# A change to a kernel

A Trainium2 kernel in Tile for eight cores. Each change is traced through the code before it is run; then its result is given, and at the end why.

## The inputs

From the reference program:

~~~python
kernel_name = 'mk_xattn_ffn_d2_seqx_r4_c03969'
~~~

The reference program's inputs, by name, type and shape, before any split over the cores:

~~~text
x: bfloat16 [64, 128, 256]
ctx_1024: bfloat16 [64, 128, 256]
L0_xattn_igate_w: bfloat16 [4, 768]
L0_xattn_igate_b: bfloat16 [4]
L0_xattn_fgate_w: bfloat16 [4, 768]
L0_xattn_fgate_b: bfloat16 [4]
L0_xattn_out_w: bfloat16 [256]
L0_ffn_weight: bfloat16 [256, 256]
L1_xattn_Wq: bfloat16 [256, 256]
L1_xattn_Wkv: bfloat16 [256, 512]
L1_ffn_w_gate: bfloat16 [1024, 256]
L1_ffn_w_up: bfloat16 [1024, 256]
L1_ffn_w_down: bfloat16 [256, 1024]
~~~

## The kernel

This version passes the check below.

~~~python
import itertools
from concourse import mybir
from concourse.libnrt import get_dma_mask_from_physical, logical_to_physical_core_id
A = mybir.AluOpType
F = mybir.ActivationFunctionType
X = mybir.AxisListType
ET = mybir.EngineType
BF = mybir.dt.bfloat16
F32 = mybir.dt.float32
F16 = mybir.dt.float16
NB = 8
S = 128
E = 256
NH = 4
DH = 64
INNER = 1024
LN_EPS = 1e-5
NEG = -1.0e30
R16 = 1536.0
ORDER = (
    12, 14, 0, 14, 0, 12, 15, 14, 13, 0, 13, 1, 0, 1, 0, 14, 1, 16, 1, 14, 0, 16, 0, 0,
    1, 3, 0, 3, 0, 16, 1, 2, 1, 1, 0, 0, 3, 1, 1, 2, 0, 1, 3, 1, 2, 1, 0, 3,
    1, 15, 2, 0, 3, 15, 15, 1, 0, 3, 3, 16, 1, 0, 15, 0, 15, 2, 3, 1, 15, 0, 3, 2,
    1, 0, 15, 3, 0, 3, 2, 2, 1, 0, 3, 16, 1, 16, 2, 2, 0, 3, 1, 1, 16, 3, 15, 0,
    16, 1, 0, 3, 0, 1, 0, 2, 2, 3, 1, 0, 3, 1, 0, 2, 1, 3, 0, 0, 16, 16, 2, 1,
    0, 3, 1, 2, 1, 1, 3, 0, 3, 2, 0, 1, 2, 2, 0, 1, 3, 0, 1, 0, 0, 2, 2, 3,
    0, 2, 1, 2, 3, 0, 0, 0, 1, 1, 0, 0, 1, 2, 3, 0, 2, 3, 1, 2, 2, 0, 3, 1,
    1, 1, 0, 0, 0, 0, 3, 2, 3, 3, 2, 1, 1, 2, 3, 3, 2, 2, 3, 0, 2, 1, 0, 3,
    2, 3, 3, 1, 4, 2, 1, 1, 1, 1, 4, 4, 2, 3, 1, 3, 3, 3, 3, 2, 2, 4, 5, 3,
    3, 2, 1, 5, 3, 5, 4, 6, 3, 2, 6, 4, 6, 3, 3, 3, 3, 2, 2, 2, 4, 5, 7, 2,
    2, 4, 3, 6, 4, 3, 7, 4, 2, 7, 4, 10, 6, 4, 2, 5, 10, 10, 6, 2, 2, 2, 2, 5,
    6, 7, 4, 6, 2, 11, 10, 2, 6, 5, 9, 4, 6, 5, 10, 6, 11, 11, 7, 10, 6, 5, 7, 10,
    11, 9, 9, 6, 10, 5, 11, 10, 6, 5, 10, 10, 11, 9, 8, 5, 10, 5, 11, 7, 9, 11, 10, 5,
    9, 7, 11, 9, 8, 8, 10, 9, 11, 11, 8, 9, 11, 7, 9, 9, 11, 9, 8, 7, 9, 8, 11, 8,
    8, 7, 9, 8, 7, 8, 8, 7, 8, 8, 7, 8,
)
BANKS = (
    0, 7, 2, 4, 7, 0, 6, 5, 4, 2, 6, 4, 0, 2, 0, 4, 6, 0, 5, 4, 6, 1, 2, 6, 4, 5, 3, 2, 5, 4, 7, 6,
    5, 7, 4, 6, 6, 7, 5, 4, 7, 6, 7, 6, 5, 4, 0, 2, 7, 6, 5, 0, 4, 6, 2, 0, 4, 7, 6, 2, 7, 0, 4, 7,
    6, 0, 6, 2, 7, 4, 6, 0, 7, 6, 5, 4, 2, 5, 4, 5, 0, 4, 7, 6, 5, 4, 7, 6, 5, 7, 6, 7,
)
NT = 0
PW = 4
QF = 1e-5 / 127.0
R8 = 192.0
def input_shard_spec():
    shard = (("core_a", "core_b", "hbm"), None, None)
    rows = (("core_a", "core_b", "hbm"), None)
    return {"x": shard, "ctx_1024": shard, "L1_ffn_w_gate": rows, "L1_ffn_w_up": rows,
            "L1_ffn_w_down": (None, ("core_a", "core_b", "hbm"))}
def _phys(arm, rank):
    base = arm.logical - arm.logical % 8
    return logical_to_physical_core_id(base + rank, arm.node_id_4, trn_type="TRN2")
def _mask(arm, src, dst):
    return get_dma_mask_from_physical(_phys(arm, src), _phys(arm, dst))
def kernel(tc, ins, outs):
    nc = tc.nc
    V, AC, PL, PE, SP = nc.vector, nc.scalar, nc.gpsimd, nc.tensor, nc.sync
    with tc.sbuf_pool(name="sb", bufs=1) as sb, tc.psum_pool(name="ps", bufs=1) as pp:
        def T(name, shape, dt=BF):
            return sb.tile(shape, dt, name=name)
        def R(tag, shape, dt=BF, bufs=2):
            return sb.tile(shape, dt, name=tag, tag=tag, bufs=bufs)
        wide, narrow = itertools.cycle((0, 2, 4)), itertools.cycle((6, 7))
        place = []
        def bank(n):
            if place:
                return place.pop()
            return next(wide if n == 2 else narrow)
        def ptile(shape, dt, name, n):
            return pp.tile(shape, dt, name=name, offset=2048 * bank(n))
        def mm2(name="mm2", dt=F32):
            return ptile([128, 2, 512], dt, name, 2)
        def tp(name="tp", dt=BF):
            return ptile([128, 4, 128], dt, name, 1)
        def sm(shape, name="sm", dt=F32):
            return ptile(shape, dt, name, 1)
        x = T("x", [128, NB, E])
        c = T("c", [128, NB, E])
        xr = ins["x"].rearrange("b s e -> s b e")
        cr = ins["ctx_1024"].rearrange("b s e -> s b e")
        AC.dma_start(out=c[:, 0:4], in_=cr[:, 0:4])
        SP.dma_start(out=x[:, 0:4], in_=xr[:, 0:4])
        AC.dma_start(out=c[:, 4:8], in_=cr[:, 4:8])
        SP.dma_start(out=x[:, 4:8], in_=xr[:, 4:8])
        AC.preload_act_table_set("natural_log_exp_and_others")
        gw = T("gw", [8, 3 * E])
        SP.dma_start(out=gw[0:4], in_=ins["L0_xattn_igate_w"][:, :])
        SP.dma_start(out=gw[4:8], in_=ins["L0_xattn_fgate_w"][:, :])
        gb = T("gb", [1, 2, NH])
        for j, nm in enumerate(("L0_xattn_igate_b", "L0_xattn_fgate_b")):
            SP.dma_start(out=gb[:, j], in_=ins[nm][:].rearrange("(o h) -> o h", o=1))
        wf = T("wf", [128, 2, E])
        SP.dma_start(out=wf[:], in_=ins["L0_ffn_weight"].rearrange("(k p) i -> p k i", p=128))
        wl = T("wl", [128, 3, 2, 128])
        SP.dma_start(out=wl[:, 0].rearrange("p k i -> p (k i)"), in_=ins["L1_ffn_w_gate"][:, :])
        SP.dma_start(out=wl[:, 1].rearrange("p k i -> p (k i)"), in_=ins["L1_ffn_w_up"][:, :])
        SP.dma_start(out=wl[:, 2], in_=ins["L1_ffn_w_down"].rearrange("(k p) i -> p k i", p=128))
        wq = T("wq", [128, 2, E])
        SP.dma_start(out=wq[:], in_=ins["L1_xattn_Wq"].rearrange("(k p) i -> p k i", p=128))
        wkv = T("wkv", [128, 2, 2 * E])
        SP.dma_start(out=wkv[:], in_=ins["L1_xattn_Wkv"].rearrange("(k p) i -> p k i", p=128))
        wo = T("wo", [128, E])
        SP.dma_start(out=wo[:], in_=ins["L0_xattn_out_w"][:].rearrange("(o e) -> o e", o=1).broadcast_to([128, E]))
        idb = T("idb", [128, 128])
        PL.memset(idb[:], 0.0)
        PL.affine_select(idb[:], idb[:], pattern=[[-1, 128]], compare_op=A.not_equal,
                         fill=1.0, base=0, channel_multiplier=1)
        id32 = T("id32", [128, 128], F32)
        idh = T("idh", [128, 128], F16)
        V.tensor_copy(idh[:], idb[:])
        cm = T("cm", [128, 128])
        V.memset(cm[:], 0.0)
        PL.affine_select(cm[:], cm[:], pattern=[[1, 128]], compare_op=A.is_ge,
                         fill=NEG, base=0, channel_multiplier=-1)
        ind = T("ind", [128, 32])
        V.memset(ind[64:128], 0.0)
        indm = T("indm", [128, 32])
        cen = T("cen", [128, 128])
        V.memset(cen[:], 0.0)
        V.memset(cen[0:64, 0:64], -1.0 / DH)
        V.memset(cen[64:128, 64:128], -1.0 / DH)
        ones32 = T("ones32", [128, 128], F32)
        PL.memset(ones32[:], 1.0)
        oneb = T("oneb", [128, 128])
        PL.memset(oneb[:], 1.0)
        va = T("va", [128, NB, NH, DH + 1])
        PL.memset(va[:, :, :, DH:DH + 1], 1.0)
        wfa = T("wfa", [128, 2, E])
        kTa = T("kTa", [128, 2, NB, S])
        vv = T("vv", [128, NB, E])
        def rsqrt(dst, src, scale, bias):
            AC.activation(dst, src, F.Ln, scale=scale, bias=bias)
            return AC.activation(dst, dst, F.Exp, scale=-0.5)
        def transpose_in(src, ident):
            t = tp(dt=src.dtype)
            for k in range(2):
                for b in range(2):
                    PE.transpose(t[:, k * 2 + b], src[:, b, k * 128:(k + 1) * 128], ident[:])
            return t[:].rearrange("p (k b) s -> p k b s", k=2)
        def a_copy(dst, src):
            AC.activation(dst, src, F.Copy)
        q = T("q", [128, NB, E])
        qT = T("qT", [128, 2, NB, S])
        cT = T("cT", [128, 2, NB, S])
        e8 = T("e8", [128, 32], F32)
        asp = T("asp", [128, 128])
        PL.memset(asp[64:128], 0.0)
        msp = T("msp", [128, 128])
        PL.memset(msp[64:128], 0.0)
        wsc = T("wsc", [128, 4], F32)
        wiv = T("wiv", [128, 4], F32)
        wsn = T("wsn", [128, 4], F32)
        asum = T("asum", [128, 4], F32)
        alls = T("alls", [128, 8, 4], F32)
        mine = T("mine", [128, 3 * E])
        allw = T("allw", [128, 8, 3 * E])
        w1 = T("w1", [128, E])
        mhalf = T("mhalf", [128, 2], F32)
        PL.memset(mhalf[:], -0.5)
        half = T("half", [128, 2], F32)
        PL.memset(half[:], 0.5)
        exps, lns = [], []
        def powr(dst, src, scale):
            PL.tensor_scalar(dst, src, scale, LN_EPS, A.mult, A.add)
            PL.tensor_tensor(dst, dst, mhalf[:], A.pow)
        x1 = T("x1", [128, NB, E])
        x2 = T("x2", [128, NB, E])
        x3 = T("x3", [128, NB, E], F32)
        xqT = T("xqT", [128, 2, NB, S])
        sgx = T("sgx", [128, NB], F32)
        sux = T("sux", [128, NB], F32)
        wqT = T("wqT", [128, 2, 2, 128])
        wkT = T("wkT", [128, 2, 2, 128])
        def prologue():
            V.tensor_copy(id32[:], idb[:])
            V.tensor_copy(ind[0:32], idb[0:32, 0:32])
            V.tensor_copy(ind[32:64], idb[32:64, 32:64])
            V.tensor_tensor(cen[:], cen[:], idb[:], A.add)
            V.tensor_scalar(indm[:], ind[:], -1.0, None, A.mult)
            mvs, rss = [], []
            for g in range(2):
                st = T(f"st{g}", [128, 4, 6], F32)
                mv = T(f"mv{g}", [128, 4, 2], F32)
                rs = T(f"rs{g}", [128, 4], F32)
                for i in range(4):
                    V.bn_stats(st[:, i], x[:, 4 * g + i])
                for i in range(4):
                    V.bn_aggr(mv[:, i], st[:, i])
                if g == 1:
                    rsqrt(rss[0][:], mvs[0][:, :, 1], 1.0, LN_EPS)
                for h in range(2):
                    sl = slice(4 * g + 2 * h, 4 * g + 2 * h + 2)
                    a_copy(cT[:, :, sl], transpose_in(c[:, sl], idb))
                mvs.append(mv)
                rss.append(rs)
            rsqrt(rss[1][:], mvs[1][:, :, 1], 1.0, LN_EPS)
            gt = sm([128, 6, 8], "gt", BF)
            for k in range(6):
                PE.transpose(gt[:, k], gw[:, k * 128:(k + 1) * 128], idb[0:8, 0:8])
            gts = T("gts", [128, 6, 8], F32)
            gwt = T("gwt", [128, 4, 8])
            a_copy(gts[:], gt[:])
            gps_ = mm2("gps")
            gps = gps_[:, 0, 0:64].rearrange("p (j b h) -> p j b h", j=2, b=NB)
            for j in range(2):
                PE.matmul(gps[:, j], lhsT=oneb[0:1], rhs=gb[:, j].unsqueeze(1).broadcast_to([1, NB, NH]),
                          start=(j == 0), stop=False, skip_group_check=True)
            def gate_part(ks, bs):
                for k in ks:
                    for b in bs:
                        src = cT[:, k - 2, b] if k >= 2 else qT[:, k, b]
                        PE.matmul(gps[:, :, b], lhsT=src, rhs=gwt[:, k].rearrange("p (j h) -> p j h", j=2),
                                  start=False, stop=(b == NB - 1 and k == 1), skip_group_check=True)
            for b in range(NB):
                V.tensor_scalar(q[:, b], x[:, b], mvs[b // 4][:, b % 4, 0:1], rss[b // 4][:, b % 4:b % 4 + 1],
                                A.subtract, A.mult)
                if b == 3:
                    V.tensor_copy(gwt[:, 0:2], gts[:, 0:2])
                    V.tensor_tensor(gwt[:, 2:4], gts[:, 2:4], gts[:, 4:6], A.add)
            for pr in range(4):
                sl = slice(2 * pr, 2 * pr + 2)
                tq = tp() if pr % 2 else ptile([128, 4, 512], BF, "tq", 2)[:, :, 0:128]
                for k in range(2):
                    for i in range(2):
                        PE.transpose(tq[:, 2 * k + i], q[:, 2 * pr + i, k * 128:(k + 1) * 128], idb[:])
                (a_copy if pr < 2 else V.tensor_copy)(qT[:, :, sl], tq[:].rearrange("p (k b) s -> p k b s", k=2) if pr % 2 else tq.rearrange("p (k b) s -> p k b s", k=2))
                if pr == 1:
                    gate_part((2, 3), range(NB))
            gate_part((0, 1), range(NB))
            jk = T("jk", [128, 512])
            for j, f in enumerate((wf[:].rearrange("p a b -> p (a b)"),) + tuple(
                    wl[:, k].rearrange("p a b -> p (a b)") for k in range(3))):
                AC.activation(jk[:, 0:f.shape[1]], f, F.Abs, accum_out=asum[:, j:j + 1])
            gsb = T("gsb", [128, 64], F32)
            V.tensor_copy(gsb[:], gps_[:, 0, 0:64])
            gp = mm2("gp")[0:64, 0, 0:128]
            PE.transpose(gp, gsb[:], id32[:])
            fab = T("fab", [32, 128], F32)
            AC.activation(fab[:], gp[32:64], F.Abs)
            AC.activation(fab[:], fab[:], F.Exp, scale=-1.0)
            AC.activation(fab[:], fab[:], F.Ln, bias=1.0)
            fmn = T("fmn", [32, 128], F32)
            V.tensor_scalar(fmn[:], gp[32:64], 0.0, None, A.min)
            V.tensor_copy(wqT[:], transpose_in(wq[:], idb))
            V.tensor_copy(wkT[:], transpose_in(wkv[:, :, 0:E], idb))
            for _ in centred_values(0):
                pass
            cs = T("cs", [32, 129], F32)
            V.memset(cs[:, 0:1], 0.0)
            V.tensor_tensor_scan(cs[:, 1:129], fmn[:], fab[:], 0.0, A.add, A.subtract)
            al = T("al", [32, 128], F32)
            V.tensor_tensor(al[:], gp[0:32], cs[:, 0:128], A.subtract)
            mx = T("mx", [32, 128], F32)
            V.tensor_tensor_scan(mx[:], al[:], al[:], -3.0e38, A.max, A.max)
            a_copy(asp[0:32], al[:])
            kv = keys_values()
            next(kv)
            V.tensor_tensor(asp[32:64], al[:], asp[0:32], A.subtract)
            V.tensor_copy(msp[0:32], mx[:])
            V.tensor_tensor(msp[32:64], mx[:], msp[0:32], A.subtract)
            en = T("en", [32, 128], F32)
            V.tensor_tensor(en[:], cs[:, 1:129], mx[:], A.add)
            V.tensor_scalar(en[:], en[:], -1.0, 25.0, A.mult, A.min)
            AC.activation(en[:], en[:], F.Exp)
            return en, kv
        def thresholds(en):
            ent = sm([128, 32], "ent")
            PE.transpose(ent[:], en[:], id32[0:32, 0:32])
            yield
            AC.activation(e8[:], ent[:], F.Copy, scale=8.0, bias=8.0e-8)
        def centred_values(h):
            vp = mm2("vc")
            vv4 = vp[:].rearrange("p i (b j d) -> p (i b) j d", b=2, j=2)
            for b in range(4):
                for j in range(2):
                    PE.matmul(vv4[:, b, j], lhsT=cT[:, j, 4 * h + b], rhs=cen[:], start=True, stop=True)
            yield
            a_copy(va[:, 4 * h:4 * h + 4, :, 0:DH], vp[:].rearrange("p i (b h d) -> p (i b) h d", b=2, h=NH))
        def ternary(f, j):
            V.tensor_scalar(f, f, wiv[:, j:j + 1], R8, A.mult, A.add)
            V.tensor_scalar(f, f, R8 + 1.0, R8 - 1.0, A.min, A.max)
        def linear0_weights():
            tot = sm([128, 1], "tot")
            PE.matmul(tot[:], lhsT=ones32[:], rhs=asum[:, 0:1], start=True, stop=True)
            yield
            V.tensor_scalar(wsc[:, 0:1], tot[:], 1.0 / (E * E), 1e-5, A.mult, A.max)
            V.reciprocal(wiv[:, 0:1], wsc[:, 0:1])
            ternary(wf[:].rearrange("p a b -> p (a b)"), 0)
            yield
            wfm = T("wfm", [128, 2], F32)
            V.tensor_reduce(wfm[:], wf[:], axis=X.X, op=A.add)
            V.tensor_scalar(wfm[:], wfm[:], 1.0 / E, None, A.mult)
            for k in range(2):
                V.tensor_scalar(wf[:, k], wf[:, k], wfm[:, k:k + 1], wsc[:, 0:1], A.subtract, A.mult)
            yield
            t = transpose_in(wf[:], idb)
            yield
            V.tensor_copy(wfa[:].rearrange("p k (a o) -> p k a o", a=2), t)
        def mlp_weights(cc):
            cc.wait_inc(cc.sems[0], 16, acquire=[alls[:]])
            tot = sm([128, 8, 4], "tot2")
            PE.matmul(tot[:].rearrange("p r j -> p (r j)"), lhsT=ones32[:],
                      rhs=alls[:].rearrange("p r j -> p (r j)"), start=True, stop=True)
            yield
            wts_ = T("wts_", [128, 3], F32)
            V.tensor_reduce(wts_[:], tot[:, :, 1:4].rearrange("p r j -> p j r"), axis=X.X, op=A.add)
            V.tensor_scalar(wsc[:, 1:4], wts_[:], 1.0 / (E * INNER), 1e-5, A.mult, A.max)
            V.reciprocal(wiv[:, 1:4], wsc[:, 1:4])
            PL.tensor_scalar(wsn[:, 1:3], wsc[:, 1:3], QF, 1.0, A.mult, A.mult)
            PL.tensor_scalar(wsn[:, 3:4], wsc[:, 3:4], 1.0 / 127.0, 1.0, A.mult, A.mult)
            yield
            for k in range(3):
                ternary(wl[:, k].rearrange("p a b -> p (a b)"), k + 1)
            yield
            for k in range(3):
                t = tp()
                for i in range(2):
                    PE.transpose(t[:, i], wl[:, k, i], idb[:])
                yield
                V.tensor_scalar(mine[:, k * E:(k + 1) * E], t[:, 0:2].rearrange("p a b -> p (a b)"), -R8, None, A.add)
                yield
            cc.remote_dma_broadcast_einops(allw[:], mine[:], remote_sem=cc.sems[1], repeat="R p f -> S p R f")
            cc.wait_inc(cc.sems[1], 16, acquire=[allw[:]])
        def keys_values():
            gq = mm2("gq")
            g32 = T("g32", [128, 2, E], F32)
            gsum = T("gsum", [128, 2], F32)
            gT = T("gT", [128, 2, E])
            for j in range(2):
                for k in range(2):
                    PE.matmul(gq[:, j, 0:E], lhsT=wkT[:, k, j], rhs=wqT[:, k].rearrange("p a b -> p (a b)"),
                              start=(k == 0), stop=(k == 1))
                AC.activation(g32[:, j], gq[:, j, 0:E], F.Copy, scale=1.0 / 16.0, accum_out=gsum[:, j:j + 1])
            yield
            V.tensor_scalar(gsum[:], gsum[:], -1.0 / E, None, A.mult)
            for j in range(2):
                V.tensor_scalar(gT[:, j], g32[:, j], gsum[:, j:j + 1], None, A.add)
            yield
            for h in range(2):
                vp = mm2("vp")
                vpv = vp[:].rearrange("p i (b e) -> p (i b) e", b=2)
                for i in range(4):
                    for j in range(2):
                        PE.matmul(vpv[:, i], lhsT=cT[:, j, 4 * h + i], rhs=wkv[:, j, E:2 * E],
                                  start=(j == 0), stop=(j == 1))
                yield
                a_copy(vv[:, 4 * h:4 * h + 4], vpv)
                yield
            for i in range(2):
                kp = mm2("kp")
                for hf in range(2):
                    for j in range(2):
                        PE.matmul(kp[:, hf], lhsT=gT[:, j, i * 128:(i + 1) * 128],
                                  rhs=cT[:, j, 4 * hf:4 * hf + 4].rearrange("p b s -> p (b s)"),
                                  start=(j == 0), stop=(j == 1))
                yield
                a_copy(kTa[:, i], kp[:].rearrange("p a (b s) -> p (a b) s", b=4))
                yield
        def sequence_pair(pr):
            bs = (2 * pr, 2 * pr + 1)
            sl = slice(2 * pr, 2 * pr + 2)
            def W(tag, shape, dt=BF):
                return R(tag, shape, dt, bufs=3 if tag in ("r_de", "r_cc", "r_xc") else 4)
            qk = mm2("qk")
            for r in range(2):
                for i, b in enumerate(bs):
                    for j in range(2):
                        PE.matmul(qk[:, r, i * 256 + j * 128:i * 256 + (j + 1) * 128],
                                  lhsT=cT[64 * r:64 * r + 64, j, b], rhs=qT[64 * r:64 * r + 64, j, b],
                                  start=True, stop=True)
            yield
            dd = mm2("dd")
            for i in range(2):
                for r in range(2):
                    PE.matmul(dd[:, r, i * 256:(i + 1) * 256].rearrange("p (j s) -> p j s", j=2), lhsT=idb[:],
                              rhs=cm[:].unsqueeze(1).broadcast_to([128, 2, 128]),
                              start=(i == 0), stop=False, skip_group_check=True)
            for m in range(2):
                if m == 1:
                    yield
                for i, b in enumerate(bs):
                    for j in range(2):
                        for r in range(2):
                            row = 4 * b + 2 * j + r
                            o1 = dd[:, r, i * 256 + j * 128:i * 256 + (j + 1) * 128]
                            if m == 0:
                                PE.matmul(o1, lhsT=asp[:], rhs=ind[:, row:row + 1].broadcast_to([128, 128]),
                                          start=False, stop=False, skip_group_check=True)
                            else:
                                PE.matmul(o1, lhsT=indm[:, row:row + 1].broadcast_to([128, 128]), rhs=msp[:],
                                          start=False, stop=(i == 1 and j == 1), skip_group_check=True)
            yield
            de = W("r_de", [128, 2, 512])
            cc_ = W("r_cc", [128, 2, 512])
            AC.activation(de[:], dd[:], F.Exp)
            yield
            V.tensor_tensor(cc_[:], qk[:], de[:], A.mult)
            yield
            hc = W("r_hc", [128, 2, NH, DH])
            sq = W("r_sq", [128, 2, NH, DH])
            sa = W("r_sa", [128, 2, NH], F32)
            hv = mm2("hp")
            hv4 = hv[:, :, 0:NH * (DH + 1)].rearrange("p i (h d) -> p i h d", h=NH)
            for i, b in enumerate(bs):
                for h in range(NH):
                    j, r = h // 2, h % 2
                    PE.matmul(hv4[:, i, h], lhsT=cc_[:, r, i * 256 + j * 128:i * 256 + (j + 1) * 128],
                              rhs=va[:, b, h], start=True, stop=True)
            yield
            a_copy(hc[:], hv4[:, :, :, 0:DH])
            AC.activation(sa[:], hv4[:, :, :, DH], F.Abs)
            yield
            hw = W("r_hw", [128, 2, E])
            PL.tensor_tensor(hw[:], hc[:].rearrange("p b h d -> p b (h d)"),
                             w1[:].unsqueeze(1).broadcast_to([128, 2, E]), A.mult)
            yield
            AC.activation(sq[:], hc[:], F.Square)
            yield
            ss = W("r_ss", [128, 8], F32)
            nn = W("r_nn", [128, 8], F32)
            V.scalar_tensor_tensor(nn[:], sa[:].rearrange("p b h -> p (b h)"), 8.0e-8, e8[:, 8 * pr:8 * pr + 8], A.add, A.max)
            yield
            V.scalar_tensor_tensor(nn[:], nn[:], LN_EPS * DH, nn[:], A.mult, A.mult)
            yield
            V.tensor_reduce(ss[:], sq[:].rearrange("p b h d -> p (b h) d"), axis=X.X, op=A.add)
            yield
            V.tensor_tensor(nn[:], ss[:], nn[:], A.add)
            yield
            hs = W("r_hs", [128, 2, NH], F32)
            lns.append(rsqrt(hs[:].rearrange("p b h -> p (b h)"), nn[:], 1.0 / DH, 0.0))
            yield
            t1 = W("r_t1", [128, 2, E])
            V.tensor_tensor(t1[:].rearrange("p b (h d) -> p b h d", h=NH),
                            hw[:].rearrange("p b (h d) -> p b h d", h=NH),
                            hs[:].unsqueeze(3).broadcast_to([128, 2, NH, DH]), A.mult)
            yield
            V.tensor_tensor(x1[:, sl], t1[:], x[:, sl], A.add)
            yield
            t = transpose_in(x1[:, sl], idb)
            yield
            st = W("r_st1", [128, 2, 6], F32)
            mv = W("r_mv1", [128, 2, 2], F32)
            for i in range(2):
                V.bn_stats(st[:, i], x1[:, 2 * pr + i])
            yield
            for i in range(2):
                V.bn_aggr(mv[:, i], st[:, i])
            yield
            xT = W("r_x1T", [128, 2, 2, S])
            a_copy(xT[:], t)
            yield
            r = W("r_r1", [128, 2], F32)
            lns.append(rsqrt(r[:], mv[:, :, 1], 1.0, LN_EPS))
            yield
            fo = sm([128, 2, E], "fo")
            for i in range(2):
                for k in range(2):
                    PE.matmul(fo[:, i], lhsT=xT[:, k, i], rhs=wfa[:, k], start=(k == 0), stop=(k == 1))
            yield
            s2 = W("r_s2", [128, 2], F32)
            for i in range(2):
                V.scalar_tensor_tensor(x2[:, 2 * pr + i], fo[:, i], r[:, i:i + 1], x1[:, 2 * pr + i], A.mult, A.add,
                                       accum_out=s2[:, i:i + 1])
            yield
            t = transpose_in(x2[:, sl], idb)
            yield
            xT = W("r_x2T", [128, 2, 2, S])
            a_copy(xT[:], t)
            yield
            q2 = W("r_q2", [128, 2], F32)
            for i in range(2):
                jk = R("r_jk2", [128, E])
                AC.activation(jk[:], x2[:, 2 * pr + i], F.Square, accum_out=q2[:, i:i + 1])
            yield
            m = W("r_m2_", [128, 2], F32)
            z = W("r_z2", [128, 2], F32)
            V.scalar_tensor_tensor(m[:], s2[:], 1.0 / (E * E), s2[:], A.mult, A.mult)
            yield
            V.scalar_tensor_tensor(z[:], q2[:], 1.0 / E, m[:], A.mult, A.subtract)
            yield
            V.tensor_scalar(z[:], z[:], 0.0, None, A.max)
            yield
            r = W("r_r2", [128, 2], F32)
            if pr < PW:
                lns.append(rsqrt(r[:], z[:], 1.0, LN_EPS))
            else:
                powr(r[:], z[:], 1.0)
            yield
            sc = sm([128, 2, S], "sc")
            for i in range(2):
                for k in range(2):
                    PE.matmul(sc[:, i], lhsT=xT[:, k, i], rhs=kTa[:, k, 2 * pr + i], start=(k == 0), stop=(k == 1))
            yield
            nm = W("r_nm", [128, 2], F32)
            V.tensor_reduce(nm[:], sc[:], axis=X.X, op=A.max, negate=True)
            yield
            V.tensor_tensor(nm[:], nm[:], r[:], A.mult)
            yield
            pe_ = W("r_pe", [128, 2, S])
            ps = W("r_ps", [128, 2], F32)
            for i in range(2):
                last = AC.activation(pe_[:, i], sc[:, i], F.Exp, scale=r[:, i:i + 1], bias=nm[:, i:i + 1],
                                     accum_out=ps[:, i:i + 1])
            exps.append(last)
            yield
            pt = tp()
            for i in range(2):
                PE.transpose(pt[:, i], pe_[:, i], idb[:])
            yield
            pT = W("r_pT1", [128, 2, S])
            a_copy(pT[:], pt[:, 0:2])
            yield
            rc = W("r_rc", [128, 2], F32)
            V.reciprocal(rc[:], ps[:])
            yield
            av = sm([128, 2, E], "av")
            for i in range(2):
                PE.matmul(av[:, i], lhsT=pT[:, i], rhs=vv[:, 2 * pr + i], start=True, stop=True)
            yield
            sm3 = W("r_sm3", [128, 2], F32)
            for i in range(2):
                b = 2 * pr + i
                V.scalar_tensor_tensor(x3[:, b], av[:, i], rc[:, i:i + 1], x2[:, b], A.mult, A.add,
                                       accum_out=sm3[:, i:i + 1])
            yield
            V.tensor_scalar(sm3[:], sm3[:], -1.0 / E, None, A.mult)
            yield
            xc = W("r_xc", [128, 2, E], F32)
            for i in range(2):
                PL.tensor_scalar(xc[:, i], x3[:, 2 * pr + i], 1.0, sm3[:, i:i + 1], A.mult, A.add)
                yield
            sq3 = W("r_sq3", [128, 2], F32)
            for i in range(2):
                jk = R("r_jk3", [128, E])
                AC.activation(jk[:], x3[:, 2 * pr + i], F.Square, bias=sm3[:, i:i + 1],
                              accum_out=sq3[:, i:i + 1])
            yield
            sd = W("r_sd", [128, 2], F32)
            PL.tensor_scalar(sq3[:], sq3[:], QF * QF / E, QF * QF * LN_EPS, A.mult, A.add)
            PL.tensor_tensor(sd[:], sq3[:], half[:], A.pow)
            yield
            am = W("r_am", [128, 2], F32)
            V.tensor_reduce(am[:], xc[:], axis=X.X, op=A.max, apply_absolute_value=True)
            yield
            V.scalar_tensor_tensor(am[:], am[:], 1.0 / 127.0, sd[:], A.mult, A.max)
            yield
            qs = W("r_qs", [128, 2], F32)
            V.reciprocal(qs[:], am[:])
            yield
            xq = W("r_xq", [128, 2, E], F16)
            for i in range(2):
                PL.tensor_scalar(xq[:, i], xc[:, i], qs[:, i:i + 1], R16, A.mult, A.add)
            yield
            r3 = W("r_r3", [128, 2], F32)
            PL.tensor_tensor(r3[:], sq3[:], mhalf[:], A.pow)
            PL.tensor_tensor(r3[:], r3[:], am[:], A.mult)
            yield
            if 2 * pr < NT:
                PL.tensor_scalar(sgx[:, sl], r3[:], wsn[:, 1:2], 0.5, A.mult, A.mult)
                PL.tensor_scalar(sux[:, sl], r3[:], wsn[:, 2:3], 1.0, A.mult, A.mult)
                PL.tensor_tensor(sux[:, sl], sux[:, sl], sgx[:, sl], A.mult)
            else:
                PL.tensor_scalar(sgx[:, sl], r3[:], wsn[:, 1:2], 1.0, A.mult, A.mult)
                PL.tensor_scalar(sux[:, sl], r3[:], wsn[:, 2:3], 1.0, A.mult, A.mult)
            yield
            t = transpose_in(xq[:], idh)
            yield
            AC.activation(xqT[:, :, sl], t, F.Copy, bias=-R16)
        ys = {}
        def mlp(b):
            gu = []
            for w in (0, E):
                dst = mm2("gu")
                gu.append(dst)
                for n in range(2):
                    for k in range(2):
                        PE.matmul(dst[:, n].rearrange("p (r o) -> p r o", r=4), lhsT=xqT[:, k, b],
                                  rhs=allw[:, 4 * n:4 * n + 4, w + k * 128:w + (k + 1) * 128],
                                  start=(k == 0), stop=(k == 1))
                yield
            gg, uu = gu
            sg = R("r_sg", [128, INNER], bufs=3)
            gf = gg[:].rearrange("p a b -> p (a b)")
            if b < NT:
                act = AC.activation(sg[:], gf, F.Tanh, scale=sgx[:, b:b + 1])
                before = lns
            else:
                act = AC.activation(sg[:], gf, F.Silu, scale=sgx[:, b:b + 1])
                before = exps
            for e in before:
                tc.add_manual_dep(act.ins, e.ins.name, mybir.DependencyInfo(
                    mybir.DependencyClass.NoSync, mybir.DependencyReason.DATA), reason="table sets in turn")
            yield
            if b < NT:
                V.scalar_tensor_tensor(sg[:], sg[:], 1.0, gf, A.add, A.mult)
                yield
            p = R("r_p", [128, INNER], bufs=3)
            m1 = R("r_m1", [128, 1], F32, bufs=4)
            V.tensor_tensor_reduce(p[:], sg[:], uu[:].rearrange("p a b -> p (a b)"), sux[:, b:b + 1], 1e-5,
                                   A.mult, A.max, accum_out=m1[:])
            yield
            jn = R("r_jn", [128, INNER])
            m2 = R("r_m2", [128, 1], F32, bufs=4)
            qs = R("r_qp", [128, 1], F32, bufs=4)
            V.tensor_scalar(jn[:], p[:], -1.0, m1[:], A.mult, A.max, accum_out=m2[:])
            yield
            qs = R("r_qp", [128, 1], F32, bufs=4)
            yc = R("r_yc", [128, 1], F32, bufs=4)
            m3 = R("r_m3", [128, 1], F32, bufs=4)
            V.tensor_scalar(m3[:], m2[:], 1.0 / 127.0, None, A.mult)
            yield
            V.reciprocal(qs[:], m3[:])
            yield
            pq = R("r_pq", [128, INNER], F16)
            V.tensor_scalar(pq[:], p[:], qs[:], R16, A.mult, A.add)
            V.tensor_scalar(yc[:], m2[:], wsn[:, 3:4], None, A.mult)
            yield
            pT = R("r_pT", [128, 8, 128], bufs=3)
            for h in range(2):
                t = tp(dt=F16)
                for k in range(4):
                    PE.transpose(t[:, k], pq[:, (4 * h + k) * 128:(4 * h + k + 1) * 128], idh[:])
                yield
                AC.activation(pT[:, 4 * h:4 * h + 4], t[:], F.Copy, bias=-R16)
                yield
            yp = sm([128, E], "yp")
            for k in range(8):
                PE.matmul(yp[:], lhsT=pT[:, k], rhs=allw[:, k, 2 * E:3 * E], start=(k == 0), stop=(k == 7))
            yield
            y = T(f"y{b}", [128, E])
            V.scalar_tensor_tensor(y[:], yp[:], yc[:], x3[:, b], A.mult, A.add)
            ys[b] = y
        with tc.manual_schedule(engines={ET.DVE, ET.Activation, ET.PE}):
            en, kv = prologue()
            PL.tensor_scalar(w1[:], wo[:], 1.0, None, A.add)
            with tc.collective(replica_groups=[list(range(8))], shared_outs=[alls[:], allw[:]], sems=2) as cc:
                cc.remote_dma_broadcast_einops(alls[:], asum[:], remote_sem=cc.sems[0], repeat="R p f -> S p R f")
                parts = ([sequence_pair(p) for p in range(4)] + [mlp(b) for b in range(NB)]
                         + [centred_values(1), thresholds(en), linear0_weights(), kv, mlp_weights(cc)])
                place.extend(reversed(BANKS))
                for n in ORDER:
                    next(parts[n], None)
        gat = T("gat", [128, 8, NB, E])
        ov = outs[0].rearrange("(c b) s e -> s c b e", c=8)
        with tc.collective(replica_groups=[list(range(8))], shared_outs=[gat[:]], sems=NB) as cc:
            for arm in tc.SwitchCoreId([ET.Pool, ET.SP], n=256):
                r = arm.logical % 8
                if r == 0:
                    cc.wait_entry_barrier(synchronizes=[gat[:]])
                    n = sum(bin(_mask(arm, i, 0)).count("1") for i in range(1, 8))
                    for b in ys:
                        cc.wait_inc(cc.sems[b], n, acquire=[gat[:, :, b]])
                        SP.dma_start(out=ov[:, 0, b], in_=ys[b][:])
                        SP.dma_start(out=ov[:, 1:8, b], in_=gat[:, 1:8, b])
                else:
                    for b in ys:
                        cc.remote_dma(gat[:, r, b], ys[b][:], remote_sem=cc.sems[b],
                                      pid=_phys(arm, 0) % 8, routing_id=arm.pa.rid,
                                      dma_engine_mask=_mask(arm, r, 0))
~~~

## The check

Each version is built for the chip and then run in the instruction-level simulator with its race detector on. The run must end, and the outputs must be finite and agree with the reference within bounds. A version can fail by a data race, a semaphore race, a deadlock, NaN or inf, wrong values, a read of memory that it has not written, or a refusal by the build. The simulator fills memory that was never written with NaN and refuses most reads of bytes that still belong to an earlier tile. Tile gives a tile its slot at its first write; tiles of one tag take their slots in the order in which the code first writes them, while other ready work may be reordered; a deadlock over slots is found when the kernel is built.

## Change 1, to the kernel above

~~~diff
--- before.py
+++ after.py
@@ -1,4 +1,5 @@
 import itertools
+from functools import partial as later
 from concourse import mybir
 from concourse.libnrt import get_dma_mask_from_physical, logical_to_physical_core_id
 A = mybir.AluOpType
@@ -17,27 +18,28 @@
 LN_EPS = 1e-5
 NEG = -1.0e30
 R16 = 1536.0
+POOL = 100
 ORDER = (
-    12, 14, 0, 14, 0, 12, 15, 14, 13, 0, 13, 1, 0, 1, 0, 14, 1, 16, 1, 14, 0, 16, 0, 0,
-    1, 3, 0, 3, 0, 16, 1, 2, 1, 1, 0, 0, 3, 1, 1, 2, 0, 1, 3, 1, 2, 1, 0, 3,
-    1, 15, 2, 0, 3, 15, 15, 1, 0, 3, 3, 16, 1, 0, 15, 0, 15, 2, 3, 1, 15, 0, 3, 2,
-    1, 0, 15, 3, 0, 3, 2, 2, 1, 0, 3, 16, 1, 16, 2, 2, 0, 3, 1, 1, 16, 3, 15, 0,
-    16, 1, 0, 3, 0, 1, 0, 2, 2, 3, 1, 0, 3, 1, 0, 2, 1, 3, 0, 0, 16, 16, 2, 1,
-    0, 3, 1, 2, 1, 1, 3, 0, 3, 2, 0, 1, 2, 2, 0, 1, 3, 0, 1, 0, 0, 2, 2, 3,
-    0, 2, 1, 2, 3, 0, 0, 0, 1, 1, 0, 0, 1, 2, 3, 0, 2, 3, 1, 2, 2, 0, 3, 1,
-    1, 1, 0, 0, 0, 0, 3, 2, 3, 3, 2, 1, 1, 2, 3, 3, 2, 2, 3, 0, 2, 1, 0, 3,
-    2, 3, 3, 1, 4, 2, 1, 1, 1, 1, 4, 4, 2, 3, 1, 3, 3, 3, 3, 2, 2, 4, 5, 3,
-    3, 2, 1, 5, 3, 5, 4, 6, 3, 2, 6, 4, 6, 3, 3, 3, 3, 2, 2, 2, 4, 5, 7, 2,
-    2, 4, 3, 6, 4, 3, 7, 4, 2, 7, 4, 10, 6, 4, 2, 5, 10, 10, 6, 2, 2, 2, 2, 5,
-    6, 7, 4, 6, 2, 11, 10, 2, 6, 5, 9, 4, 6, 5, 10, 6, 11, 11, 7, 10, 6, 5, 7, 10,
-    11, 9, 9, 6, 10, 5, 11, 10, 6, 5, 10, 10, 11, 9, 8, 5, 10, 5, 11, 7, 9, 11, 10, 5,
-    9, 7, 11, 9, 8, 8, 10, 9, 11, 11, 8, 9, 11, 7, 9, 9, 11, 9, 8, 7, 9, 8, 11, 8,
-    8, 7, 9, 8, 7, 8, 8, 7, 8, 8, 7, 8,
+    14, 0, 0, 14, 15, 13, 0, 13, 14, 1, 0, 1, 0, 14, 1, 16, 1, 14, 0, 16, 0, 1, 3, 116,
+    0, 3, 100, 0, 16, 1, 3, 1, 0, 0, 2, 3, 101, 2, 0, 0, 3, 1, 16, 2, 2, 1, 0, 12,
+    1, 1, 12, 15, 0, 1, 2, 1, 0, 15, 3, 1, 2, 3, 15, 0, 2, 103, 1, 3, 0, 3, 1, 1,
+    2, 102, 2, 0, 3, 1, 2, 2, 1, 1, 3, 1, 15, 2, 15, 16, 3, 1, 2, 3, 16, 2, 0, 0,
+    15, 1, 3, 15, 2, 1, 3, 1, 2, 1, 2, 3, 15, 3, 1, 2, 2, 1, 3, 0, 1, 1, 2, 2,
+    3, 1, 0, 16, 16, 3, 1, 3, 2, 0, 1, 3, 2, 0, 1, 0, 16, 3, 116, 1, 1, 16, 0, 2,
+    0, 1, 0, 0, 1, 2, 0, 3, 1, 2, 0, 101, 2, 1, 2, 101, 1, 2, 2, 101, 0, 2, 2, 3,
+    3, 1, 0, 1, 101, 0, 0, 3, 2, 3, 0, 101, 1, 0, 3, 2, 1, 3, 101, 2, 2, 0, 3, 6,
+    0, 100, 3, 100, 3, 0, 100, 2, 6, 6, 2, 0, 3, 2, 0, 7, 102, 102, 100, 2, 2, 7, 6, 100,
+    3, 0, 7, 102, 3, 3, 6, 0, 3, 100, 4, 6, 2, 3, 6, 2, 3, 7, 103, 4, 103, 102, 4, 5,
+    6, 3, 103, 2, 4, 6, 2, 5, 102, 6, 3, 5, 7, 102, 6, 9, 4, 6, 3, 5, 9, 103, 9, 6,
+    103, 4, 7, 5, 4, 103, 3, 9, 8, 3, 4, 10, 5, 6, 5, 9, 4, 10, 10, 5, 9, 7, 9, 4,
+    5, 7, 11, 5, 10, 11, 11, 9, 10, 5, 4, 5, 11, 9, 7, 4, 5, 9, 10, 11, 7, 4, 10, 5,
+    10, 9, 7, 4, 9, 10, 11, 8, 11, 8, 11, 9, 10, 8, 7, 10, 11, 9, 10, 7, 8, 11, 10, 8,
+    7, 8, 8, 11, 10, 8, 11, 8, 8, 11, 8, 8, 11, 8,
 )
 BANKS = (
-    0, 7, 2, 4, 7, 0, 6, 5, 4, 2, 6, 4, 0, 2, 0, 4, 6, 0, 5, 4, 6, 1, 2, 6, 4, 5, 3, 2, 5, 4, 7, 6,
-    5, 7, 4, 6, 6, 7, 5, 4, 7, 6, 7, 6, 5, 4, 0, 2, 7, 6, 5, 0, 4, 6, 2, 0, 4, 7, 6, 2, 7, 0, 4, 7,
-    6, 0, 6, 2, 7, 4, 6, 0, 7, 6, 5, 4, 2, 5, 4, 5, 0, 4, 7, 6, 5, 4, 7, 6, 5, 7, 6, 7,
+    7, 0, 2, 6, 4, 6, 3, 2, 0, 6, 2, 0, 4, 0, 3, 6, 0, 2, 6, 4, 0, 7, 6, 4, 7, 3, 6, 0, 2, 6, 5, 4,
+    2, 3, 1, 2, 4, 5, 3, 4, 5, 7, 6, 7, 5, 4, 0, 5, 2, 4, 6, 0, 5, 4, 2, 4, 6, 1, 0, 2, 1, 4, 6, 1,
+    0, 2, 4, 0, 6, 1, 4, 0, 7, 6, 5, 4, 7, 6, 7, 5, 4, 0, 7, 6, 5, 4, 7, 6, 5, 7, 6, 7,
 )
 NT = 0
 PW = 4
@@ -161,6 +163,7 @@
         half = T("half", [128, 2], F32)
         PL.memset(half[:], 0.5)
         exps, lns = [], []
+        pend = [[] for _ in range(17)]
         def powr(dst, src, scale):
             PL.tensor_scalar(dst, src, scale, LN_EPS, A.mult, A.add)
             PL.tensor_tensor(dst, dst, mhalf[:], A.pow)
@@ -307,8 +310,8 @@
             V.tensor_reduce(wts_[:], tot[:, :, 1:4].rearrange("p r j -> p j r"), axis=X.X, op=A.add)
             V.tensor_scalar(wsc[:, 1:4], wts_[:], 1.0 / (E * INNER), 1e-5, A.mult, A.max)
             V.reciprocal(wiv[:, 1:4], wsc[:, 1:4])
-            PL.tensor_scalar(wsn[:, 1:3], wsc[:, 1:3], QF, 1.0, A.mult, A.mult)
-            PL.tensor_scalar(wsn[:, 3:4], wsc[:, 3:4], 1.0 / 127.0, 1.0, A.mult, A.mult)
+            pend[16].append([later(PL.tensor_scalar, wsn[:, 1:3], wsc[:, 1:3], QF, 1.0, A.mult, A.mult),
+                             later(PL.tensor_scalar, wsn[:, 3:4], wsc[:, 3:4], 1.0 / 127.0, 1.0, A.mult, A.mult)])
             yield
             for k in range(3):
                 ternary(wl[:, k].rearrange("p a b -> p (a b)"), k + 1)
@@ -319,8 +322,10 @@
                     PE.transpose(t[:, i], wl[:, k, i], idb[:])
                 yield
                 V.tensor_scalar(mine[:, k * E:(k + 1) * E], t[:, 0:2].rearrange("p a b -> p (a b)"), -R8, None, A.add)
-                yield
-            cc.remote_dma_broadcast_einops(allw[:], mine[:], remote_sem=cc.sems[1], repeat="R p f -> S p R f")
+                if k == 2:
+                    pend[16].append([later(cc.remote_dma_broadcast_einops, allw[:], mine[:], remote_sem=cc.sems[1],
+                                           repeat="R p f -> S p R f")])
+                yield
             cc.wait_inc(cc.sems[1], 16, acquire=[allw[:]])
         def keys_values():
             gq = mm2("gq")
@@ -410,10 +415,9 @@
             yield
             a_copy(hc[:], hv4[:, :, :, 0:DH])
             AC.activation(sa[:], hv4[:, :, :, DH], F.Abs)
-            yield
             hw = W("r_hw", [128, 2, E])
-            PL.tensor_tensor(hw[:], hc[:].rearrange("p b h d -> p b (h d)"),
-                             w1[:].unsqueeze(1).broadcast_to([128, 2, E]), A.mult)
+            pend[pr].append([later(PL.tensor_tensor, hw[:], hc[:].rearrange("p b h d -> p b (h d)"),
+                                   w1[:].unsqueeze(1).broadcast_to([128, 2, E]), A.mult)])
             yield
             AC.activation(sq[:], hc[:], F.Square)
             yield
@@ -470,7 +474,7 @@
             yield
             q2 = W("r_q2", [128, 2], F32)
             for i in range(2):
-                jk = R("r_jk2", [128, E])
+                jk = R("r_jk2", [128, E], bufs=1)
                 AC.activation(jk[:], x2[:, 2 * pr + i], F.Square, accum_out=q2[:, i:i + 1])
             yield
             m = W("r_m2_", [128, 2], F32)
@@ -480,12 +484,12 @@
             V.scalar_tensor_tensor(z[:], q2[:], 1.0 / E, m[:], A.mult, A.subtract)
             yield
             V.tensor_scalar(z[:], z[:], 0.0, None, A.max)
-            yield
             r = W("r_r2", [128, 2], F32)
             if pr < PW:
+                yield
                 lns.append(rsqrt(r[:], z[:], 1.0, LN_EPS))
             else:
-                powr(r[:], z[:], 1.0)
+                pend[pr].append([later(powr, r[:], z[:], 1.0)])
             yield
             sc = sm([128, 2, S], "sc")
             for i in range(2):
@@ -525,20 +529,20 @@
                                        accum_out=sm3[:, i:i + 1])
             yield
             V.tensor_scalar(sm3[:], sm3[:], -1.0 / E, None, A.mult)
-            yield
             xc = W("r_xc", [128, 2, E], F32)
             for i in range(2):
-                PL.tensor_scalar(xc[:, i], x3[:, 2 * pr + i], 1.0, sm3[:, i:i + 1], A.mult, A.add)
-                yield
+                pend[pr].append([later(PL.tensor_scalar, xc[:, i], x3[:, 2 * pr + i], 1.0, sm3[:, i:i + 1],
+                                       A.mult, A.add)])
+            yield
             sq3 = W("r_sq3", [128, 2], F32)
             for i in range(2):
-                jk = R("r_jk3", [128, E])
+                jk = R("r_jk3", [128, E], bufs=1)
                 AC.activation(jk[:], x3[:, 2 * pr + i], F.Square, bias=sm3[:, i:i + 1],
                               accum_out=sq3[:, i:i + 1])
-            yield
             sd = W("r_sd", [128, 2], F32)
-            PL.tensor_scalar(sq3[:], sq3[:], QF * QF / E, QF * QF * LN_EPS, A.mult, A.add)
-            PL.tensor_tensor(sd[:], sq3[:], half[:], A.pow)
+            pend[pr].append([
+                later(PL.tensor_scalar, sq3[:], sq3[:], QF * QF / E, QF * QF * LN_EPS, A.mult, A.add),
+                later(PL.tensor_tensor, sd[:], sq3[:], half[:], A.pow)])
             yield
             am = W("r_am", [128, 2], F32)
             V.tensor_reduce(am[:], xc[:], axis=X.X, op=A.max, apply_absolute_value=True)
@@ -547,22 +551,16 @@
             yield
             qs = W("r_qs", [128, 2], F32)
             V.reciprocal(qs[:], am[:])
-            yield
             xq = W("r_xq", [128, 2, E], F16)
-            for i in range(2):
-                PL.tensor_scalar(xq[:, i], xc[:, i], qs[:, i:i + 1], R16, A.mult, A.add)
-            yield
+            pend[pr].append([later(PL.tensor_scalar, xq[:, i], xc[:, i], qs[:, i:i + 1], R16, A.mult, A.add)
+                             for i in range(2)])
             r3 = W("r_r3", [128, 2], F32)
-            PL.tensor_tensor(r3[:], sq3[:], mhalf[:], A.pow)
-            PL.tensor_tensor(r3[:], r3[:], am[:], A.mult)
-            yield
-            if 2 * pr < NT:
-                PL.tensor_scalar(sgx[:, sl], r3[:], wsn[:, 1:2], 0.5, A.mult, A.mult)
-                PL.tensor_scalar(sux[:, sl], r3[:], wsn[:, 2:3], 1.0, A.mult, A.mult)
-                PL.tensor_tensor(sux[:, sl], sux[:, sl], sgx[:, sl], A.mult)
-            else:
-                PL.tensor_scalar(sgx[:, sl], r3[:], wsn[:, 1:2], 1.0, A.mult, A.mult)
-                PL.tensor_scalar(sux[:, sl], r3[:], wsn[:, 2:3], 1.0, A.mult, A.mult)
+            pend[pr].append([later(PL.tensor_tensor, r3[:], sq3[:], mhalf[:], A.pow),
+                             later(PL.tensor_tensor, r3[:], r3[:], am[:], A.mult)])
+            half_g = 0.5 if 2 * pr < NT else 1.0
+            pend[pr].append([
+                later(PL.tensor_scalar, sgx[:, sl], r3[:], wsn[:, 1:2], half_g, A.mult, A.mult),
+                later(PL.tensor_scalar, sux[:, sl], r3[:], wsn[:, 2:3], half_g, A.mult, A.mult)])
             yield
             t = transpose_in(xq[:], idh)
             yield
@@ -595,24 +593,23 @@
             if b < NT:
                 V.scalar_tensor_tensor(sg[:], sg[:], 1.0, gf, A.add, A.mult)
                 yield
-            p = R("r_p", [128, INNER], bufs=3)
-            m1 = R("r_m1", [128, 1], F32, bufs=4)
+            p = R("r_p", [128, INNER], bufs=4)
+            m1 = R("r_m1", [128, 1], F32, bufs=8)
             V.tensor_tensor_reduce(p[:], sg[:], uu[:].rearrange("p a b -> p (a b)"), sux[:, b:b + 1], 1e-5,
                                    A.mult, A.max, accum_out=m1[:])
             yield
-            jn = R("r_jn", [128, INNER])
-            m2 = R("r_m2", [128, 1], F32, bufs=4)
-            qs = R("r_qp", [128, 1], F32, bufs=4)
+            jn = R("r_jn", [128, INNER], bufs=1)
+            m2 = R("r_m2", [128, 1], F32, bufs=8)
+            qs = R("r_qp", [128, 1], F32, bufs=8)
             V.tensor_scalar(jn[:], p[:], -1.0, m1[:], A.mult, A.max, accum_out=m2[:])
             yield
-            qs = R("r_qp", [128, 1], F32, bufs=4)
-            yc = R("r_yc", [128, 1], F32, bufs=4)
-            m3 = R("r_m3", [128, 1], F32, bufs=4)
+            yc = R("r_yc", [128, 1], F32, bufs=8)
+            m3 = R("r_m3", [128, 1], F32, bufs=8)
             V.tensor_scalar(m3[:], m2[:], 1.0 / 127.0, None, A.mult)
             yield
             V.reciprocal(qs[:], m3[:])
             yield
-            pq = R("r_pq", [128, INNER], F16)
+            pq = R("r_pq", [128, INNER], F16, bufs=3)
             V.tensor_scalar(pq[:], p[:], qs[:], R16, A.mult, A.add)
             V.tensor_scalar(yc[:], m2[:], wsn[:, 3:4], None, A.mult)
             yield
@@ -631,7 +628,7 @@
             y = T(f"y{b}", [128, E])
             V.scalar_tensor_tensor(y[:], yp[:], yc[:], x3[:, b], A.mult, A.add)
             ys[b] = y
-        with tc.manual_schedule(engines={ET.DVE, ET.Activation, ET.PE}):
+        with tc.manual_schedule(engines={ET.DVE, ET.Activation, ET.PE, ET.Pool}):
             en, kv = prologue()
             PL.tensor_scalar(w1[:], wo[:], 1.0, None, A.add)
             with tc.collective(replica_groups=[list(range(8))], shared_outs=[alls[:], allw[:]], sems=2) as cc:
@@ -640,7 +637,11 @@
                          + [centred_values(1), thresholds(en), linear0_weights(), kv, mlp_weights(cc)])
                 place.extend(reversed(BANKS))
                 for n in ORDER:
-                    next(parts[n], None)
+                    if n < POOL:
+                        next(parts[n], None)
+                    else:
+                        for call in pend[n - POOL].pop(0):
+                            call()
         gat = T("gat", [128, 8, NB, E])
         ov = outs[0].rearrange("(c b) s e -> s c b e", c=8)
         with tc.collective(replica_groups=[list(range(8))], shared_outs=[gat[:]], sems=NB) as cc:
~~~

### Trace

1. Hunks in order.
- `later` is `functools.partial`; `POOL = 100`; new `ORDER`, and new `BANKS` (92 entries).
- `pend` holds 17 lists of deferred Pool calls. `wsn`, the `allw` broadcast, `hw`, `xc`, `sd`, `xq`, `r3` and `sgx`/`sux` move into it, and some yields go.
- Tags: `r_jk2`, `r_jk3`, `r_jn` get 1 buffer; `r_p` 4; `r_pq` 3; `r_m1`, `r_m2`, `r_qp`, `r_yc`, `r_m3` 8. The unused first `qs` of `mlp` is merged into the written one.
- Pool joins `manual_schedule`, and the loop pops `pend[n - POOL]`.

2. Segments of `sequence_pair` after the edit: qk 1, dd 2-3, exp 4, cc 5, hv 6, hc 7 (queues hw), t1 14, x1 transpose 16, its copy 19, fo 21-22, x2 transpose 23-24, `yield` then rsqrt 29, sc 30, exp 33, pt 34-35, av 37-38, sm3 39 (queues xc0, xc1), sq3 40 (queues sd), am reduce 41, am/sd 42, qs 43 (queues xq, r3, sg), transpose 44, xqT 45. Seven Pool items per pair. `mlp` has 14 segments.

3. Is a deferred producer ever traced after its reader? That would be a read of unwritten bytes.
- Pair 0: segment 7 is entry 21 of row 1 and `100` is entry 3 of row 2; segment 14 is entry 23 there. Row 9 runs 0(40), 100 xc0, 100 xc1, 0(41), 100 sd, 0(42), 0(43), 100 xq, 100 r3; row 10 has 0(44), 0(45), 100 sg, then 4(1), and 4(3) reads `sgx`.
- Pair 1: row 7 gives 1(39), 101, 1(40), 101, 1(41), 101; row 8 gives 1(42), 1(43), 101 xq, 101 r3, 1(44), 1(45), 101 sg, then 6(1).
- Pair 2: xc0 and xc1 in row 9 precede 2(41); sd in row 10 precedes 2(42); xq precedes 2(44) in row 11; sg precedes 9(3).
- Pair 3: both xc in row 10, 3(41), sd, 3(42), 3(43), xq, then row 12 r3, sg, 3(44), 3(45), 10(1). 8(1) falls between 3(44) and 3(45) but belongs to batch 4, which is pair 2.
Each list is popped exactly seven times, so no `pop(0)` meets an empty list.

4. `mlp_weights`: 16(2) at entry 20 of row 1 queues `wsn`; `116` is entry 24. Rows 2, 4 and 6 bring it to 16(9), which queues the broadcast after `mine` k=2. The second `116` follows two entries later, and 16(10), the `cc.wait_inc(cc.sems[1], 16, ...)`, three after that. Could a wait precede its own broadcast on Pool? No: broadcast is traced first on every core, and the Pool work before it is only `w1`, the first broadcast, `wsn` and four `hw`. The increment count is unchanged.

5. Other producers. linear0 gets five steps in row 1, before fo at 0(21) or 1(21). keys_values gets nine steps, ending at entry 13 of row 5; 1(30) is entry 22. centred_values(1) ends at entry 3 of row 3, before 3(6) and 2(6). thresholds ends in row 1, before any segment 9.

6. PSUM. The allocations are 40 + 40 + 12 = 92, equal to `BANKS`. First trips: tot 7, qk0 0-1, dd0 2-3, ent 6, qk1 4-5, dd1 6-7 (tot and ent already read), linear transpose 3 after 0(4), tot2 2, hv0 0-1 after 0(5).
Middle: sc1 5, fo2 4 beside live 7 (weights tp) and 6 (x1 of pair 3); then t0 2, tp 3, fo3 1; gg of part 6 at 0-1, uu 2-3 while av2 is 5; gg of 7 at 6-7 while pt3 is 4; uu of 7 at 0-1 after 6(3).
Last: gg of 8 holds 2-3 from row 12 to 8(3), during which 5, 6, 7, 4, 1, 0 serve the others; uu of 8 takes 0-1; final yp are 6 and 7. A walk through all 92 finds no allocation whose bank still has a reader traced later.

7. Ring tags: can a first write wait for a release behind itself?
- `r_xc` (3 buffers) is written in order 1, 0, 2, 3; pair 3 needs pair 1's xq, issued in row 8. `r_de` and `r_cc` see pair 0 finished long before pair 2.
- `r_p` (4): 10(4) needs a slot; 7(8) is traced before it and 6's went to 9. Later ones likewise.
- `r_pq` (3): 9(8) in row 13 precedes 5(11) and 4(11), whose transposes free slots. Is that a cycle? DVE waits on PE there. PE on the way runs 11(1), 11(2), 5(11), 4(11); banks 6 and 7 were released by 10(4), earlier on DVE, and bank 1 by 5(10) on ACT. None needs DVE beyond 9(8), so PE proceeds.
- `r_pT` (3): 7(10) precedes 4(13), but 5(13) is earlier; even waiting for 4(13) asks only for 4(12), earlier on ACT.
- One-buffer `r_jk2`, `r_jk3` and `r_jn` are junk outputs, each written by a single engine and never read.
These are delays, not cycles.

8. SBUF space, tiles rounded up to 32 bytes per partition, everything counted as live together. Single tiles through `gT`: 90,016. `y0`..`y7` 4,096 gives 94,112; `gat` 32,768 gives 126,880. `r_de` and `r_cc` 12,288; six 4,096 tags 24,576; `r_pe` and `r_pT1` 4,096; `r_xc` 6,144; `r_xq` 4,096; two junks 1,024; small pair tags 2,816: 181,920. `mlp`: sg 6,144, p 8,192, jn 2,048, pq 6,144, pT 6,144, smalls 1,280: 211,872. The Trainium skill's SBUF page gives about 208 KiB usable; about 1,000 bytes remain. Narrow, but it closes.

9. Values and legality. `half_g` is 1.0 with `NT = 0`, as in the former else branch. `powr` is not reached, since `pr < PW`. The partials bind tile views at creation, so later rebinding of `r`, `qs` or `jk` is harmless. Pool operands stay in SBUF, among them hc, w1, x3, sm3, sq3, xc, wsn; none is PSUM, which the skill's PSUM page forbids to GpSimd. Tile supplies the waits in trace order, so cross-core staleness on Pool has its semaphores.

10. Weighing: no producer trails its reader, no bank overlaps and no wait cycle was found. The riskiest new access is the t1 and am reads of deferred `hw` and `xc`, closed by the `100`..`103` entries ahead of them in `ORDER`; the space margin is the other thin place. A pass is expected.

Verdict before the run: it passes the check (chance of passing: 87 in 100).

### Result

The version passed the check.

## Why change 1 passed

A near version deadlocked:

~~~text
concourse.bass_interp.DeadlockException: Deadlock detected!
Tile r_p_1249 (needed by I-1251, InstCustomDveAnt from kernel.py::600) is waiting for a slot of tag 'r_p' (without tag= or offset=, a tile's tag is its name) of pool 'sb' (bufs=3); all of that tag's slots are held by r_p_1146, r_p_1177, r_p_1236.
If the tiles on a line above must be live at the same time, raise bufs= for their tag or give some of them another tag.
Core 0, ins I-1263, InstTensorScalarPtr from kernel.py::616 deadlocked waiting for instruction I-1251, InstCustomDveAnt from kernel.py::600 to start in instruction I-1263
[cut]
~~~

From that version to this one (the hunks that bear on the fault; 11 others are left out):

~~~diff
--- before.py
+++ after.py
@@ -18,28 +19,29 @@
 NEG = -1.0e30
 R16 = 1536.0
+POOL = 100
 ORDER = (
-    0, 0, 15, 14, 0, 14, 1, 0, 14, 1, 2, 0, 1, 1, 14, 13, 14, 0, 13, 1, 16, 0, 0, 0,
-    12, 0, 16, 1, 0, 12, 0, 2, 16, 1, 1, 3, 1, 0, 2, 1, 1, 0, 3, 1, 2, 0, 3, 1,
-    2, 1, 15, 3, 0, 2, 1, 15, 15, 3, 2, 2, 0, 16, 15, 0, 15, 1, 2, 0, 3, 2, 0, 16,
-    1, 2, 2, 16, 0, 0, 3, 3, 1, 15, 2, 15, 0, 2, 1, 16, 3, 0, 2, 16, 0, 3, 16, 16,
-    0, 0, 2, 3, 3, 2, 1, 0, 2, 1, 1, 15, 0, 3, 2, 1, 0, 0, 3, 2, 0, 1, 3, 2,
-    2, 1, 0, 3, 0, 3, 3, 1, 0, 1, 2, 0, 0, 1, 0, 3, 3, 1, 2, 1, 0, 3, 1, 2,
-    3, 1, 2, 0, 0, 0, 2, 1, 3, 0, 0, 0, 3, 1, 2, 2, 3, 1, 0, 2, 2, 0, 0, 0,
-    0, 1, 1, 3, 3, 2, 1, 2, 1, 0, 2, 3, 0, 1, 1, 1, 2, 3, 3, 3, 1, 1, 4, 3,
-    2, 2, 3, 3, 1, 4, 4, 1, 1, 1, 1, 1, 2, 3, 5, 2, 2, 2, 2, 3, 1, 3, 4, 5,
-    2, 2, 3, 1, 2, 5, 7, 4, 2, 3, 7, 7, 4, 2, 2, 2, 2, 3, 3, 3, 4, 5, 6, 3,
-    3, 4, 2, 6, 6, 7, 2, 4, 3, 4, 4, 8, 4, 7, 3, 5, 8, 8, 7, 3, 3, 3, 3, 5,
-    7, 6, 9, 3, 8, 4, 3, 7, 9, 9, 8, 7, 5, 4, 11, 7, 8, 5, 8, 9, 7, 5, 7, 11,
-    5, 8, 11, 7, 9, 6, 8, 5, 7, 8, 8, 9, 11, 10, 5, 8, 5, 9, 6, 11, 9, 8, 5, 11,
-    6, 11, 9, 6, 10, 10, 8, 11, 9, 9, 10, 6, 9, 11, 6, 6, 9, 6, 10, 11, 6, 10, 9, 10,
-    10, 11, 6, 10, 11, 10, 10, 11, 10, 10, 11, 10,
+    14, 0, 0, 14, 15, 13, 0, 13, 14, 1, 0, 1, 0, 14, 1, 16, 1, 14, 0, 16, 0, 1, 3, 116,
+    0, 3, 100, 0, 16, 1, 3, 1, 0, 0, 2, 3, 101, 2, 0, 0, 3, 1, 16, 2, 2, 1, 0, 12,
+    1, 1, 12, 15, 0, 1, 2, 1, 0, 15, 3, 1, 2, 3, 15, 0, 2, 103, 1, 3, 0, 3, 1, 1,
+    2, 102, 2, 0, 3, 1, 2, 2, 1, 1, 3, 1, 15, 2, 15, 16, 3, 1, 2, 3, 16, 2, 0, 0,
+    15, 1, 3, 15, 2, 1, 3, 1, 2, 1, 2, 3, 15, 3, 1, 2, 2, 1, 3, 0, 1, 1, 2, 2,
+    3, 1, 0, 16, 16, 3, 1, 3, 2, 0, 1, 3, 2, 0, 1, 0, 16, 3, 116, 1, 1, 16, 0, 2,
+    0, 1, 0, 0, 1, 2, 0, 3, 1, 2, 0, 101, 2, 1, 2, 101, 1, 2, 2, 101, 0, 2, 2, 3,
+    3, 1, 0, 1, 101, 0, 0, 3, 2, 3, 0, 101, 1, 0, 3, 2, 1, 3, 101, 2, 2, 0, 3, 6,
+    0, 100, 3, 100, 3, 0, 100, 2, 6, 6, 2, 0, 3, 2, 0, 7, 102, 102, 100, 2, 2, 7, 6, 100,
+    3, 0, 7, 102, 3, 3, 6, 0, 3, 100, 4, 6, 2, 3, 6, 2, 3, 7, 103, 4, 103, 102, 4, 5,
+    6, 3, 103, 2, 4, 6, 2, 5, 102, 6, 3, 5, 7, 102, 6, 9, 4, 6, 3, 5, 9, 103, 9, 6,
+    103, 4, 7, 5, 4, 103, 3, 9, 8, 3, 4, 10, 5, 6, 5, 9, 4, 10, 10, 5, 9, 7, 9, 4,
+    5, 7, 11, 5, 10, 11, 11, 9, 10, 5, 4, 5, 11, 9, 7, 4, 5, 9, 10, 11, 7, 4, 10, 5,
+    10, 9, 7, 4, 9, 10, 11, 8, 11, 8, 11, 9, 10, 8, 7, 10, 11, 9, 10, 7, 8, 11, 10, 8,
+    7, 8, 8, 11, 10, 8, 11, 8, 8, 11, 8, 8, 11, 8,
 )
 BANKS = (
-    0, 2, 7, 4, 6, 2, 1, 0, 6, 0, 6, 4, 0, 6, 4, 0, 2, 4, 1, 0, 2, 4, 7, 6, 0, 4, 3, 2, 6, 3, 7, 2,
-    3, 6, 2, 7, 5, 6, 4, 7, 5, 6, 7, 5, 7, 6, 0, 2, 7, 6, 4, 7, 0, 6, 2, 4, 6, 3, 0, 2, 7, 4, 2, 6,
-    5, 4, 0, 5, 2, 7, 6, 4, 7, 6, 3, 2, 0, 3, 2, 3, 4, 2, 7, 6, 3, 2, 7, 6, 5, 7, 6, 7,
+    7, 0, 2, 6, 4, 6, 3, 2, 0, 6, 2, 0, 4, 0, 3, 6, 0, 2, 6, 4, 0, 7, 6, 4, 7, 3, 6, 0, 2, 6, 5, 4,
+    2, 3, 1, 2, 4, 5, 3, 4, 5, 7, 6, 7, 5, 4, 0, 5, 2, 4, 6, 0, 5, 4, 2, 4, 6, 1, 0, 2, 1, 4, 6, 1,
+    0, 2, 4, 0, 6, 1, 4, 0, 7, 6, 5, 4, 7, 6, 7, 5, 4, 0, 7, 6, 5, 4, 7, 6, 5, 7, 6, 7,
 )
 NT = 0
-PW = 3
+PW = 4
 QF = 1e-5 / 127.0
 R8 = 192.0
@@ -596,22 +594,21 @@
                 V.scalar_tensor_tensor(sg[:], sg[:], 1.0, gf, A.add, A.mult)
                 yield
-            p = R("r_p", [128, INNER], bufs=3)
-            m1 = R("r_m1", [128, 1], F32, bufs=4)
+            p = R("r_p", [128, INNER], bufs=4)
+            m1 = R("r_m1", [128, 1], F32, bufs=8)
             V.tensor_tensor_reduce(p[:], sg[:], uu[:].rearrange("p a b -> p (a b)"), sux[:, b:b + 1], 1e-5,
                                    A.mult, A.max, accum_out=m1[:])
             yield
-            jn = R("r_jn", [128, INNER])
-            m2 = R("r_m2", [128, 1], F32, bufs=4)
-            qs = R("r_qp", [128, 1], F32, bufs=4)
+            jn = R("r_jn", [128, INNER], bufs=1)
+            m2 = R("r_m2", [128, 1], F32, bufs=8)
+            qs = R("r_qp", [128, 1], F32, bufs=8)
             V.tensor_scalar(jn[:], p[:], -1.0, m1[:], A.mult, A.max, accum_out=m2[:])
             yield
-            qs = R("r_qp", [128, 1], F32, bufs=4)
-            yc = R("r_yc", [128, 1], F32, bufs=4)
-            m3 = R("r_m3", [128, 1], F32, bufs=4)
+            yc = R("r_yc", [128, 1], F32, bufs=8)
+            m3 = R("r_m3", [128, 1], F32, bufs=8)
             V.tensor_scalar(m3[:], m2[:], 1.0 / 127.0, None, A.mult)
             yield
             V.reciprocal(qs[:], m3[:])
             yield
-            pq = R("r_pq", [128, INNER], F16)
+            pq = R("r_pq", [128, INNER], F16, bufs=3)
             V.tensor_scalar(pq[:], p[:], qs[:], R16, A.mult, A.add)
             V.tensor_scalar(yc[:], m2[:], wsn[:, 3:4], None, A.mult)
~~~

The place that the near version's message points to is `p = R("r_p", [128, INNER], bufs=4)`. Each `p` is written by `V.tensor_tensor_reduce(p[:], ...)` and last read by `V.tensor_scalar(pq[:], p[:], qs[:], R16, ...)`, both on DVE, which `manual_schedule` keeps in `ORDER`. So no more `p` tiles may be open at once than there are slots.

In the new `ORDER` the peak comes at the fourth step of part 9. Parts 7, 4 and 5 are written but not quantised, part 6 is already released, and part 9 makes four, which exactly fills `bufs=4`. Part 4, part 5 and then part 7 quantise before part 10 writes.

The near version shows the failure. In its `ORDER`, part 4 is quantised early, parts 5, 7 and 6 then hold the three slots, and part 8's fourth step comes before part 7's eighth. The message gives `bufs=3`, three holders, and a `TensorScalarPtr` waiting for I-1251 to start. That is likely part 7's `pq` instruction queued behind part 8's reduce. Pairing ids with parts is inferred by count.

The rule, one slot per open tile and no release by an instruction queued later on the same engine, comes from the message and the code. The starting kernel passed with `bufs=3` under its own `ORDER`. The new `ORDER` with three slots is not run; by count it would also stick, at part 9.

On a chip. No chip run of this version is shown, and a pass in the simulator leaves that open.

The trace in hindsight. The forecast was right. Step 7 decided it by asking whether a first write waits for a release behind itself. For `r_p` it tested "10(4) needs a slot", where only part 9 is still open; the full moment is 9(4), with parts 7, 4, 5 and 9 open in four slots. Its "6's went to 9" fits the count, since 6(8) comes before 9(4), though which free slot Tile gives is not shown; the peak was not stated.

Step 4 is false in "the Pool work before it is only `w1`, the first broadcast, `wsn` and four `hw`": set-up instructions such as `PL.memset(idb[:], 0.0)` and the `affine_select` calls also precede. Its doubt closes more simply, since `cc.wait_inc` here executes nothing, and this core's later reads and writes of `allw` wait for the count.

Recounted and right: 92 banks, seven pops per pair, 211,872 bytes. The pass settles the space doubt.

To carry over. When an order list for manually scheduled engines is replaced, walk each ring tag through it and count the tiles written but not yet past their last reader. If that reader is on the writer's engine, the peak must not exceed `bufs`.
